# A change to a kernel

A Trainium2 kernel in raw Bass. Each change is traced through the code before it is run; then its result is given, and at the end why.

## The inputs

From the reference program:

~~~python
kernel_name = 'mk_adj_resnorm_d2_adj_r2_b4ab22'
_drawn_inputs = setup_inputs
def setup_inputs(seed: int=0):
    np.random.seed(seed)
    _w = jnp.asarray
    def _rec_inputs():
        import jax
        import jax.numpy as jnp
        _gk = jax.random.key(seed)
        x = -0.0002928 + 1 * jax.random.normal(jax.random.fold_in(_gk, 1), (8, 1024, 128), jnp.float32)
        _w = (1.0 + jnp.arange(1024, dtype=jnp.float32)) ** (-0.5)
        _w = _w / _w.mean()
        _pij = jnp.clip(0.00390625 * _w[:, None] * _w[None, :], 0.0, 1.0)
        _a = jax.random.uniform(jax.random.fold_in(_gk, 2), (1024, 1024)) < _pij
        adj = _a.astype(jnp.int32)
        return (x, adj)
    x, adj = _rec_inputs()
    def _L0_gnn_setup():
        import jax, jax.numpy as jnp
        import numpy as np
        NEG_BIG = -9000000000000000.0
        key = jax.random.key(seed)
        k1, k2, k3, k4 = jax.random.split(key, 4)
        bs, N, Fin, Fout = (8, 1024, 128, 128)
        x = jax.random.normal(k1, (bs, N, Fin), dtype=jnp.float32)
        adj = jax.random.randint(k2, (N, N), 0, 2, dtype=jnp.int32)
        W = jax.random.normal(k3, (Fin, Fout), dtype=jnp.float32) * (1.414 / np.sqrt(Fin))
        a = jax.random.normal(k4, (2 * Fout, 1), dtype=jnp.float32) * 0.1
        return {'x': x, 'adj': adj, 'W': W, 'a': a}
    _L0_gnn_all = _L0_gnn_setup()
    _L0_gnn_in = {k: v for k, v in _L0_gnn_all.items() if k in ('W', 'a')}
    del _L0_gnn_all
    def _L1_gnn_setup():
        import jax, jax.numpy as jnp
        import numpy as np
        ALPHA = 0.2
        EPS = 1e-06
        key = jax.random.key(seed)
        ks = jax.random.split(key, 8)
        B, N, D, H = (2, 1024, 128, 8)
        dh = D // H
        x = jax.random.normal(ks[0], (B, N, D), dtype=jnp.float32)
        adj = jax.random.randint(ks[1], (N, N), 0, 2, dtype=jnp.int32)
        adj = jnp.maximum(adj, jnp.eye(N, dtype=jnp.int32))
        p = jax.random.uniform(ks[2], (B, N, N), dtype=jnp.float32)
        prior = p / jnp.sum(p, axis=-1, keepdims=True)
        W = jax.random.normal(ks[3], (H, D, dh), dtype=jnp.float32) * (1.0 / np.sqrt(D))
        a_src = jax.random.normal(ks[4], (H, dh), dtype=jnp.float32) * (1.0 / np.sqrt(dh))
        a_dst = jax.random.normal(ks[5], (H, dh), dtype=jnp.float32) * (1.0 / np.sqrt(dh))
        beta_tilde = jnp.ones((), dtype=jnp.float32)
        W_out = jax.random.normal(ks[6], (D, D), dtype=jnp.float32) * (1.0 / np.sqrt(D))
        return {'x': x, 'adj': adj, 'prior': prior, 'W': W, 'a_src': a_src, 'a_dst': a_dst, 'beta_tilde': beta_tilde, 'W_out': W_out}
    _L1_gnn_all = _L1_gnn_setup()
    _L1_gnn_in = {k: v for k, v in _L1_gnn_all.items() if k in ('W', 'a_src', 'a_dst', 'beta_tilde', 'W_out')}
    del _L1_gnn_all
    return {'x': x, 'adj': adj, 'L0_gnn_W': _L0_gnn_in['W'], 'L0_gnn_a': _L0_gnn_in['a'], 'L1_gnn_W': _L1_gnn_in['W'], 'L1_gnn_a_src': _L1_gnn_in['a_src'], 'L1_gnn_a_dst': _L1_gnn_in['a_dst'], 'L1_gnn_beta_tilde': _L1_gnn_in['beta_tilde'], 'L1_gnn_W_out': _L1_gnn_in['W_out']}
def setup_inputs(seed=0):
    import zlib
    import numpy as np
    out = dict(_drawn_inputs(seed))
    spreads = {}
    factors = {}
    for name, (base, spread) in spreads.items():
        noise = np.random.default_rng([zlib.crc32(name.encode()), seed]).standard_normal(out[name].shape)
        drawn = base * np.exp(spread * noise) if base else spread * noise
        out[name] = jnp.asarray(drawn.astype(out[name].dtype))
    for name, factor in factors.items():
        out[name] = (out[name] * factor).astype(out[name].dtype)
    return out
~~~

## The kernel

This version passes the check below. Parts that the changes do not touch are left out, as marked.

~~~python
import concourse.bass as bass
from concourse import mybir
from contextlib import ExitStack
F32 = mybir.dt.float32
BF16 = mybir.dt.bfloat16
U8 = mybir.dt.uint8
FP8 = mybir.dt.float8e4
I32 = mybir.dt.int32
ALU = mybir.AluOpType
ACT = mybir.ActivationFunctionType
AX = mybir.AxisListType
RMAX = bass.bass_isa.ReduceOp.max
P = 128
BS, N, D, H = 8, 1024, 128, 8
NT = N // P
DH = D // H
NH = BS * H
KW = DH + 1
VW = 2 * KW
SLOPE = 0.2
LN_EPS = 1e-5
LOG_EPS = 1e-6
STEEP = 2.0 ** 60
EDGE_SHIFT = 5
EDGE_BYTE = 1 << EDGE_SHIFT
EDGE = 0.125
AC = (5, 6)
ACT_ELU, ACT_X1T, ACT_PROJ = 1, 2, 5
DVE_PROJ, DVE_FIN = 5, 6
PE_X1T = 3
class Links:
    def __init__(self, eng, sem, per):
        self.eng, self.sem, self.per = eng, sem, per
    def begin(self, b):
        self.b, self.k = b, 0
    def link(self, ins):
        self.k += 1
        ins.then_inc(self.sem, 1)
        self.eng.wait_ge(self.sem, self.b * self.per + self.k)
    def end(self):
        assert self.k == self.per, (self.k, self.per)
def gnn_kernel(nc, x, adj, w0, a0, w1, a_src, a_dst, beta, w_out, out):
    ctx = ExitStack()
    with ctx:
        def sb(name, shape, dt=F32, where=ctx):
            return where.enter_context(nc.sbuf_tensor(name, shape, dt))
        def sem(name):
            return ctx.enter_context(nc.semaphore(name))
        x1_dram = nc.dram_tensor("x1_scratch", (BS, N, D), F32, kind="Internal").ap()
        es_dram = nc.dram_tensor("es_scratch", (NH, N), F32, kind="Internal").ap()
# ... lines 51 to 53 left out
        Gt = sb("Gt", [P, NT, N], FP8)
# ... lines 55 to 57 left out
        Wa1 = sb("Wa1", [P, P])
        W1 = sb("W1", [P, D + 2 * H])
        WoT = sb("WoT", [P, D])
        xp = sb("xp", [P, NT, BS * D])
# ... lines 62 to 65 left out
        BD = sb("BD", [P, NT, NH, 2])
# ... lines 67 to 85 left out
        idle_v = sb("idle_v", [P, 1])
        L0 = ExitStack()
        Pt = [sb(f"Pt{q}", [P, NT, N], F32, L0) for q in range(2)]
        xin = [sb(f"xin{q}", [P, NT, D], F32, L0) for q in range(2)]
        xres0 = [sb(f"xres0{q}", [P, NT, D], F32, L0) for q in range(2)]
        hA = [sb(f"hA{q}", [P, NT, D + 1], F32, L0) for q in range(2)]
        x1b = sb("x1b", [P, NT, D], F32, L0)
        xT = sb("xT", [P, N], F32, L0)
        x1T = sb("x1T", [P, N], F32, L0)
        Rb = sb("Rb", [P, N], F32, L0)
        hp = sb("hp", [P, NT, D], F32, L0)
        et = sb("et", [P, NT, D], F32, L0)
        es_row = sb("es_row", [H, N], F32, L0)
        csx = [sb(f"csx_{q}", [P, 1], F32, L0) for q in range(2)]
        csx1 = sb("csx_l1", [P, 1], F32, L0)
        s2c = sb("s2c", [P, NT], F32, L0)
        s2p = sb("s2p", [P, NT], F32, L0)
        smax = sb("smax", [P, 4], F32, L0)
        bd = [sb(f"bd{q}", [P, 3 * NT], F32, L0) for q in range(2)]
        adj_in = [Pt[1][:, s, :].bitcast(I32) for s in range(4)]
        Gi = [Pt[1][:, 4, s * 512:(s + 1) * 512].bitcast(BF16) for s in range(2)]
# ... lines 107 to 113 left out
        a1r = Pt[1][:, 6, 2 * P:3 * P]
        L0.close()
        C = [sb(f"C{q}", [P, NT, N], U8) for q in range(2)]
        srow = [sb(f"srow{q}", [P, N]) for q in range(4)]
        Hm = [sb(f"Hm{q}", [P, NT, N], FP8) for q in range(2)]
        V = [sb(f"V{q}", [P, NT, VW, 3]) for q in range(4)]
# ... lines 120 to 125 left out
        XT = ctx.enter_context(nc.psum_tensor("XT", [P, 1024], F32))
        HH = ctx.enter_context(nc.psum_tensor("HH", [P, 3, 512], F32))
        OUT = ctx.enter_context(nc.psum_tensor("OUT", [P, 3, 512], F32))
# ... lines 129 to 131 left out
        TP = XT
        OPb = [HH[:, 2, :], OUT[:, 2, :]]
        def third(t, w):
            return [(t[:, 0:2, 0:3 * w].rearrange("p k (t w) -> p k t w", w=w), 0, 6),
                    (t[:, 2, 0:2 * w].rearrange("p (t w) -> p t w", w=w), 6, 8)]
        adj_ld = [sem(f"adj_ld{s}") for s in range(4)]
        w_ld, const_ok = sem("w_ld"), sem("const_ok")
        gi_ok, gT_ps, gt_ok, gtn_ok = sem("gi_ok"), sem("gT_ps"), sem("gt_ok"), sem("gtn_ok")
# ... lines 140 to 145 left out
        h_ok, mx_ok, gmx_ok, s2_ok, bd_lnk, R_ok = [sem(n) for n in
            ("h_ok", "mx_ok", "gmx_ok", "s2_ok", "bd_lnk", "R_ok")]
        relu_ok, P_ok, out_ps, out_rd, min_ok, elu_ok = [sem(n) for n in
            ("relu_ok", "P_ok", "out_ps", "out_rd", "min_ok", "elu_ok")]
        rs_ok, rs1_ok = sem("rs_ok"), sem("rs1_ok")
        mv_ok, x1_ok, x1_st, x1T_ps, x1T_ok = [sem(n) for n in
            ("mv_ok", "x1_ok", "x1_st", "x1T_ps", "x1T_ok")]
        xp_ps, xp_ok, ed_ok, es_ps, es_ok, es_st = [sem(n) for n in
            ("xp_ps", "xp_ok", "ed_ok", "es_ps", "es_ok", "es_st")]
        f_lnk, m_lnk, n_lnk, p_lnk, pf_lnk, pm_lnk = [sem(n) for n in
            ("f_lnk", "m_lnk", "n_lnk", "p_lnk", "pf_lnk", "pm_lnk")]
# ... lines 157 to 169 left out
        N_W = 8
        def l0_steps(eng, body):
            body(0, 0, 0)
            body(1, 1, 0)
            with eng.Fori(0, (BS - 4) // 2) as t:
                body(t * 2 + 2, 0, t + 1)
                body(t * 2 + 3, 1, t + 1)
            body(BS - 2, 0, BS // 2 - 1)
            body(BS - 1, 1, BS // 2 - 1)
        def is_first(b):
            return isinstance(b, int) and b == 0
        def before(b, n):
            return isinstance(b, int) and b < n
        def is_last(b):
            return isinstance(b, int) and b == BS - 1
        block = ctx.enter_context(nc.Block())
        @block.sync
        def _(sp):
# ... lines 188 to 202 left out
            for q in range(2):
                sp.dma_start(xres0[q][:], x_t[q]).then_inc(xr0_ld[q], 16)
            def load_in(b, q):
                sp.wait_ge(xT_ps, b + 1)
                sp.dma_start(xin[q][:], x_t[bass.ds(b + 2, 1)].rearrange("o p t d -> (o p) t d")
                             if not isinstance(b, int) else x_t[b + 2]).then_inc(xin_ld[q], 16)
            def load_res(b, q):
                sp.dma_start(xres0[q][:], x_t[bass.ds(b + 2, 1)].rearrange("o p t d -> (o p) t d")
                             if not isinstance(b, int) else x_t[b + 2]).then_inc(xr0_ld[q], 16)
            def store_es(b):
                sp.wait_ge(es_ok, b + 1)
                sp.dma_start(es_dram[bass.ds(b * H, H), :], es_row[:]).then_inc(es_st, 16)
            def store_x1(b):
                sp.wait_ge(x1_ok, b + 1)
                sp.dma_start(x1_t[bass.ds(b, 1)].rearrange("o p t d -> (o p) t d")
                             if not isinstance(b, int) else x1_t[b], x1b[:]).then_inc(x1_st, 16)
            def step(b, q):
                if not (isinstance(b, int) and b >= BS - 2):
                    load_in(b, q)
                if not before(b, 2):
                    store_es(b - 2)
                if not is_first(b):
                    store_x1(b - 1)
                    if not is_last(b):
                        load_res(b - 1, 1 - q)
# ... lines 228 to 237 left out
            def load_row(b, h):
                n = b * H + h
                if not (isinstance(b, int) and n < 4):
                    sp.wait_ge(ccmp_a, n - 3)
                    sp.wait_ge(ccmp_v, n - 3)
                sp.dma_start(srow[h % 4][:], es_dram[bass.ds(n, 1), :].rearrange("o n -> (o n)")
                             .partition_broadcast(P)).then_inc(srow_ld[h % 4], 16)
                sp.dma_start(cmph[h % 4][:].rearrange("p k t -> p (k t)"),
                             cmps[:, bass.ds(n, 1), :, :].rearrange("p o k t -> p (o k t)")).then_inc(srow_ld[h % 4], 16)
# ... lines 247 to 258 left out
        def _(pool):
# ... lines 260 to 278 left out
            pm = Links(pool, pm_lnk, 1)
            def front(b):
                pf.begin(b)
                pool.wait_ge(mx_ok, b + 1)
                if not is_first(b):
                    pool.wait_ge(R_ok, b)
                pool.tensor_tensor(idle[:], lneps[:, 0:1], lneps[:, 0:1], ALU.add)
                pf.link(pool.partition_all_reduce(smax[:, 1:2], smax[:, 0:1], P, RMAX))
                pool.tensor_tensor(smax[:, 2:3], smax[:, 1:2], rslope[:], ALU.mult).then_inc(gmx_ok, 1)
                pf.end()
            def rsqrt(links, b, ready, done):
                links.begin(b)
                pool.wait_ge(ready, b + 1)
                links.link(pool.tensor_tensor(rstd_e[:], mv[:, :, 1], lneps[:], ALU.add))
                pool.tensor_tensor(rstd[:], rstd_e[:], mhalf[:], ALU.pow).then_inc(done, 1)
                links.end()
# ... lines 295 to 298 left out
            def step(b, q, _):
                if not is_last(b):
                    front(b + 1)
                if not is_first(b):
                    rsqrt(pm, b - 1, mv_ok, rs_ok)
# ... lines 304 to 309 left out
            def values(b, h):
# ... lines 311 to 323 left out
                w = v[:].rearrange("p t f k -> p (t f) k")
                vl.link(pool.tensor_tensor(w[:, :, 1], w[:, :, 0], hi[:, :, 0], ALU.subtract))
                pool.tensor_tensor(w[:, :, 2], w[:, :, 1], hi[:, :, 1], ALU.subtract).then_inc(V_ok, 1)
                vl.end()
            pt = Links(pool, pt_lnk, 1)
            def l1_batch(b):
                for h in range(H):
                    values(b, h)
                    if h == 4 and not is_first(b):
                        rsqrt(pt, b - 1, mv1_ok, rs1_ok)
            l1_batch(0)
# ... lines 335 to 338 left out
        def _(act):
# ... lines 340 to 342 left out
            def chain(ins, k):
                ins.then_inc(lp_lnk, 1)
                act.wait_ge(lp_lnk, k)
# ... lines 346 to 348 left out
            chain(a.activation(tiny[:, 3:4], lp[:], ACT.Relu, bias=0.0), 4)
            chain(a.activation(tiny[:, 5:6], tiny[:, 4:5], ACT.Ln, bias=1.0 + LOG_EPS), 5)
            def negate_mask(t0, t1):
                a.activation(GtN[:, t0:t1, :], Gt[:, t0:t1, :], ACT.Copy, scale=-1.0, saturate=False)\
                 .then_inc(gtn_ok, 1)
            bdl = Links(act, bd_lnk, 3)
            def front(b, q):
                act.wait_ge(xT_ps, b + 1)
                a.activation(xT[:], XT[:], ACT.Copy, accum_out=csx[q][:]).then_inc(xT_ok, 1)
                act.wait_ge(mx_ok, b + 1)
                for v, t0, t1 in third(HH, D + 1):
                    last = a.activation(hA[q][:, t0:t1, 0:D] if t0 else
                                        hA[q][:, t0:t1, 0:D].rearrange("p (k t) d -> p k t d", k=2),
                                        v[..., 0:D], ACT.Copy)
                last.then_inc(h_ok, 1)
                act.wait_ge(s2_ok, b + 1)
                bdl.begin(b)
                bdl.link(a.activation(bd[q][:, 0:NT], s2p[:], ACT.Exp))
                bdl.link(a.activation(bd[q][:, NT:2 * NT], s2p[:], ACT.Exp, scale=SLOPE))
                bdl.link(a.activation(bd[q][:, 2 * NT:], bd[q][:, NT:2 * NT], ACT.Copy, scale=-1.0))
                bdl.end()
                act.wait_ge(s1_ps, b + 1)
                act.wait_ge(gmx_ok, b + 1)
                a.activation(Rb[:], XT[:], ACT.Exp, scale=1.0 - SLOPE, bias=smax[:, 2:3]).then_inc(R_ok, 1)
            def scores(b, q, between):
                act.wait_ge(R_ok, b + 1)
                if not (isinstance(b, int) and b < 2):
                    act.wait_ge(out_ps, b - 1)
                for c in range(NT):
                    a.activation(Pt[q][:, c, :], Rb[:], ACT.Relu, scale=bd[q][:, c:c + 1],
                                 bias=bd[q][:, 2 * NT + c:2 * NT + c + 1]).then_inc(relu_ok, 1)
                    if between and c in between:
                        between[c]()
            def copy_x1T(b):
                act.wait_ge(x1T_ps, b + 1)
                a.activation(x1T[:], XT[:], ACT.Copy, accum_out=csx1[:]).then_inc(x1T_ok, 1)
            def copy_proj(b):
                act.wait_ge(ed_ok, b + 1)
                for v, t0, t1 in third(HH, D + 2 * H):
                    o = xp[:, t0:t1, bass.ds(b * D, D)]
                    last = a.activation(o if t0 else o.rearrange("p (k t) d -> p k t d", k=2),
                                        v[..., 0:D], ACT.Copy)
                last.then_inc(xp_ok, 1)
                act.wait_ge(es_ps, b + 1)
                if not is_first(b):
                    act.wait_ge(es_st, b * 16)
                a.activation(es_row[:], XT[0:H, :], ACT.Copy).then_inc(es_ok, 1)
            def elu(b):
                act.wait_ge(min_ok, b + 1)
                a.activation(et[:], et[:], ACT.Exp).then_inc(elu_ok, 1)
            def step(b, q, _):
                if not is_last(b):
                    front(b + 1, 1 - q)
                between = {}
                if not is_first(b):
                    between[ACT_ELU] = lambda: elu(b - 1)
                if not before(b, 2):
                    between[ACT_X1T] = lambda: copy_x1T(b - 2)
                    between[ACT_PROJ] = lambda: copy_proj(b - 2)
                if is_last(b):
                    for c in sorted(between):
                        between[c]()
                else:
                    scores(b + 1, 1 - q, between)
            front(0, 0)
            scores(0, 0, None)
            act.wait_ge(gt_ok, NT)
            act.wait_ge(w_ok, 1)
            act.wait_ge(gT_ps, NT)
            l0_steps(act, step)
            def compare(b, h):
                n = b * H + h
                act.wait_ge(srow_ld[h % 4], (b * 2 + h // 4 + 1) * 32)
                if not (isinstance(b, int) and n < 2):
                    act.wait_ge(hm_ok, n - 1)
                for c in range(AC[h % 2]):
                    last = a.activation(C[h % 2][:, c, :], srow[h % 4][:], ACT.Sigmoid, scale=STEEP,
                                        bias=cmph[h % 4][:, 0, c:c + 1])
                last.then_inc(ccmp_a, 1)
            for k in range(2):
                compare(0, k)
                negate_mask(k * 4, k * 4 + 4)
            copy_x1T(BS - 2)
            copy_proj(BS - 2)
            elu(BS - 1)
            copy_x1T(BS - 1)
            copy_proj(BS - 1)
# ... lines 436 to 439 left out
            def copy_hT(b):
                act.wait_ge(hT_ps, b + 1)
                a.activation(hT[:], TP[:], ACT.Copy).then_inc(hT_ok, 1)
            def store_y(b):
                act.wait_ge(y_ok, b + 1)
                act.dma_start(out_t[b] if isinstance(b, int) else
                              out_t[bass.ds(b, 1)].rearrange("o p t d -> (o p) t d"), yout[:]).then_inc(y_st, 16)
            def load_res(b):
                act.dma_start(xres[:], x1_t[b] if isinstance(b, int) else
                              x1_t[bass.ds(b, 1)].rearrange("o p t d -> (o p) t d")).then_inc(xres_ld, 16)
            def l1_batch(b):
                for h in range(2 if is_first(b) else 0, H):
                    compare(b, h)
                    if h == 3 and not is_first(b):
                        copy_hT(b - 1)
                if is_first(b):
                    act.wait_ge(x1_st, 16 * BS)
                else:
                    store_y(b - 1)
                load_res(b)
# ... lines 460 to 466 left out
        def _(dve):
# ... lines 468 to 470 left out
            for k, (vec, col) in enumerate(((adb, D), (asb, D + H))):
                v.tensor_tensor(wprod[:, k * D:(k + 1) * D], W1[:, 0:D], vec, ALU.mult)
            v.tensor_copy(a1r, a1c[:, 0:1].to_broadcast([P, P])).then_inc(z_lnk, 1)
            dve.wait_ge(z_lnk, 1)
            v.tensor_reduce(W1[:, D:D + 2 * H], wprod.rearrange("p (h f) -> p h f", f=DH), AX.X, ALU.add)
            dve.wait_ge(wT_ps, 1)
            v.tensor_copy(w0T, XT[:, 0:P])
            v.tensor_copy(WoT[:], XT[:, P:2 * P])
            v.tensor_copy(W0[:, 0:D], wraw).then_inc(wT_ok, 1)
            dve.wait_ge(wa_ps, 1)
            v.tensor_copy(Wa1[:], XT[:, 2 * P:3 * P])
            v.tensor_copy(W0[:, D:D + 1], XT[:, 3 * P:3 * P + 1]).then_inc(z_lnk, 1)
            dve.wait_ge(lp_lnk, 5)
            v.tensor_tensor(tiny[:, 6:7], tiny[:, 2:3], tiny[:, 3:4], ALU.add).then_inc(z_lnk, 1)
            dve.wait_ge(z_lnk, 3)
            v.tensor_tensor(lp[:], tiny[:, 6:7], tiny[:, 5:6], ALU.mult).then_inc(w_ok, 1)
            def mask_copy(t):
                dve.wait_ge(gT_ps, t + 1)
                v.tensor_copy(Gt[:, :, t * P:(t + 1) * P],
                              OUT[:, t % 2, :].bitcast(BF16).rearrange("p (c i) -> p c i", c=NT), saturate=False).then_inc(gt_ok, 1)
            def mask_all():
                for t in range(NT):
                    dve.wait_ge(adj_ld[t % 4], 16 * (t // 4 + 1))
                    if t >= 2:
                        dve.wait_ge(gT_ps, t - 1)
                    v.tensor_scalar(Gi[t % 2], adj_in[t % 4], 0, EDGE, ALU.is_gt, ALU.mult).then_inc(gi_ok, 1)
                    if t >= 1:
                        mask_copy(t - 1)
                mask_copy(NT - 1)
                dve.wait_ge(deg_ps, 1)
                dve.wait_ge(pad_ok, 1)
                v.tensor_scalar(emptyb[0:1, :], XT[0:1, :], 0.0, EDGE, ALU.is_equal, ALU.mult).then_inc(empty_ok, 1)
            def three_parts(links, src, rest, hi, mid, lo):
                links.link(v.tensor_copy(hi, src))
                links.link(v.tensor_tensor(rest, src, hi, ALU.subtract))
                links.link(v.tensor_copy(mid, rest))
                return v.tensor_tensor(lo, rest, mid, ALU.subtract)
            fl = Links(dve, f_lnk, 4)
            pl = Links(dve, p_lnk, 3)
            ml = Links(dve, m_lnk, 1)
            nl = Links(dve, n_lnk, 3)
            def front(b, q):
                fl.begin(b)
                dve.wait_ge(h_ps, b + 1)
                if not is_first(b):
                    dve.wait_ge(gmx_ok, b)
                for hv, t0, t1 in third(HH, D + 1):
                    s = s2c[:, t0:t1]
                    last = v.tensor_copy(s if t0 else s.rearrange("p (k t) -> p k t", k=2), hv[..., D])
                if not (isinstance(b, int) and b < 2):
                    dve.wait_ge(out_ps, b - 1)
                else:
                    dve.wait_ge(pad_ok, 1)
                cr = crow0[q][0:1, :, 0:D]
                fl.link(three_parts(fl, cs0_ps, csr[:], cr[:, 0], cr[:, 1], cr[:, 2]))
                v.tensor_reduce(smax[:, 0:1], s2c[:], AX.X, ALU.max).then_inc(mx_ok, 1)
                dve.wait_ge(gmx_ok, b + 1)
                if not is_first(b):
                    dve.wait_ge(R_ok, b)
                v.tensor_scalar(s2p[:], s2c[:], smax[:, 1:2], None, ALU.subtract).then_inc(s2_ok, 1)
                fl.end()
            def scores(b, q, between):
                for c in range(NT):
                    if between and c in between:
                        between[c]()
                    dve.wait_ge(relu_ok, b * NT + c + 1)
                    v.scalar_tensor_tensor(Pt[q][:, c, :], Pt[q][:, c, :], bd[q][:, NT + c:NT + c + 1],
                                           Gt[:, c, :].bitcast(U8), ALU.add, ALU.mult).then_inc(P_ok, 1)
            def layernorm_stats(links, y, done):
                for t in range(NT):
                    last = v.bn_stats(stats[:, t, :], y[:, t, :])
                links.link(last)
                v.tensor_copy(idle_v[:], lneps[:, 0:1])
                for t in range(NT):
                    last = v.bn_aggr(mv[:, t, :], stats[:, t, :])
                last.then_inc(done, 1)
            def divide(b):
                ml.begin(b)
                dve.wait_ge(out_ps, b + 1)
                for o, t0, t1 in third(OUT, D + 1):
                    r = rden[:, t0:t1]
                    last = v.reciprocal(r if t0 else r.rearrange("p (k t) -> p k t", k=2), o[..., D])
                ml.link(last)
                if not is_first(b):
                    dve.wait_ge(x1_ok, b)
                for o, t0, t1 in third(OUT, D + 1):
                    if t0:
                        last = v.tensor_tensor(hp[:, t0:t1, :], o[..., 0:D],
                                               rden[:, t0:t1].unsqueeze(2).to_broadcast([P, t1 - t0, D]), ALU.mult)
                    else:
                        v.tensor_tensor(hp[:, 0:6, :].rearrange("p (k t) d -> p k t d", k=2), o[..., 0:D],
                                        rden[:, 0:6].rearrange("p (k t) -> p k t", k=2).unsqueeze(3)
                                        .to_broadcast([P, 2, 3, D]), ALU.mult)
                last.then_inc(out_rd, 1)
                dve.wait_ge(out_rd, b + 1)
                v.tensor_scalar(et[:], hp[:], 0.0, None, ALU.min).then_inc(min_ok, 1)
                ml.end()
            def finish(b, q, half):
                nl.begin(b)
                dve.wait_ge(xr0_ld[q], (half + 1) * 16)
                nl.link(v.scalar_tensor_tensor(hp[:], hp[:], 0.0, xres0[q][:], ALU.max, ALU.add))
                dve.wait_ge(elu_ok, b + 1)
                nl.link(v.scalar_tensor_tensor(hp[:], et[:], -1.0, hp[:], ALU.add, ALU.add))
                layernorm_stats(nl, hp, mv_ok)
                nl.end()
            def layernorm_scale(dst, y):
                for t in range(NT):
                    last = v.tensor_scalar(dst[:, t, :], y[:, t, :], mv[:, t, 0:1], rstd[:, t:t + 1],
                                           ALU.subtract, ALU.mult)
                return last
            def normalise(b):
                dve.wait_ge(rs_ok, b + 1)
                if not is_first(b):
                    dve.wait_ge(x1_st, b * 16)
                    dve.wait_ge(x1T_ps, b)
                layernorm_scale(x1b, hp).then_inc(x1_ok, 1)
            def proj(b):
                pl.begin(b)
                dve.wait_ge(xp_ps, b + 1)
                for hv, t0, t1 in third(HH, D + 2 * H):
                    for k in range(2):
                        o = edes[:, t0:t1, k, bass.ds(b * H, H)]
                        v.tensor_copy(o if t0 else o.rearrange("p (k t) h -> p k t h", k=2),
                                      hv[..., D + k * H:D + (k + 1) * H])
                if is_first(b):
                    dve.wait_ge(pad_ok, 2)
                c3 = [csum3[0:1, bass.ds(b * H, H), KW:VW - 1, k] for k in range(3)]
                three_parts(pl, cs1_ps.rearrange("o (h f) -> o h f", h=H),
                            csr[:].rearrange("o (h f) -> o h f", h=H), *c3).then_inc(ed_ok, 1)
                edn = edes[:, :, 0, bass.ds(b * H, H)].rearrange("p t e -> p e t")
                v.tensor_scalar(cmps[:, bass.ds(b * H, H), 0, :], edn, STEEP, None, ALU.mult)
                v.tensor_scalar(cmps[:, bass.ds(b * H, H), 1, :], edn, -1.0, None, ALU.mult).then_inc(cmp_ok, 1)
                pl.end()
            def step(b, q, half):
                if not is_last(b):
                    front(b + 1, 1 - q)
                between = {}
                if not before(b, 2):
                    between[DVE_PROJ] = lambda: proj(b - 2)
                if not is_first(b):
                    between[DVE_FIN] = lambda: finish(b - 1, 1 - q, half + q - 1)
                if is_last(b):
                    for c in sorted(between):
                        between[c]()
                else:
                    scores(b + 1, 1 - q, between)
                if not is_first(b):
                    normalise(b - 1)
                if is_last(b):
                    compare(0, 0)
                    compare(0, 1)
                divide(b)
            def compare(b, h):
                n = b * H + h
                dve.wait_ge(srow_ld[h % 4], (b * 2 + h // 4 + 1) * 32)
                if not (isinstance(b, int) and n < 2):
                    dve.wait_ge(hm_ok, n - 1)
                for c in range(AC[h % 2], NT):
                    last = v.tensor_scalar(C[h % 2][:, c, :], srow[h % 4][:], cmph[h % 4][:, 1, c:c + 1], None,
                                           ALU.is_gt)
                last.then_inc(ccmp_v, 1)
            front(0, 0)
            mask_all()
            scores(0, 0, None)
            l0_steps(dve, step)
            proj(BS - 2)
            finish(BS - 1, 1, BS // 2 - 1)
            normalise(BS - 1)
            proj(BS - 1)
            dve.wait_ge(cmp_ok, BS)
            v.tensor_reduce(m64[:], edes[:, :, 0, :].rearrange("p t e -> p e t"), AX.X, ALU.max).then_inc(ed_mx, 1)
            dve.wait_ge(ed_gmx, 1)
            mb = M64[:].unsqueeze(1).to_broadcast([P, NT, NH])
            v.tensor_tensor(edp[:], edes[:, :, 0, :], mb, ALU.subtract)
            v.tensor_tensor(esm[:], edes[:, :, 1, :], mb, ALU.add).then_inc(edp_ok, 1)
            dve.wait_ge(bexp_ok, 1)
            dve.wait_ge(out_ps, BS)
            v.tensor_scalar(BD[:, :, :, 1], Dexp[:], -1.0, None, ALU.mult).then_inc(head_ok, 1)
            kl = Links(dve, k_lnk, 3)
            tl = Links(dve, t_lnk, 1)
            def mask(b, h):
                n = b * H + h
                dve.wait_ge(ccmp_a, n + 1)
                dve.wait_ge(ccmp_v, n + 1)
                if not (isinstance(b, int) and n < 2):
                    dve.wait_ge(hd_ps, n - 1)
                v.scalar_tensor_tensor(Hm[h % 2][:].rearrange("p t n -> p (t n)").bitcast(I32),
                                       C[h % 2][:].rearrange("p t n -> p (t n)").bitcast(I32), EDGE_SHIFT,
                                       Gt[:].rearrange("p t n -> p (t n)").bitcast(I32),
                                       ALU.logical_shift_left, ALU.bitwise_and).then_inc(hm_ok, 1)
            def parts(b, h):
                n = b * H + h
                dve.wait_ge(hd_ps, n + 1)
                if h == 0 and not is_first(b):
                    dve.wait_ge(hc_ok, b)
                v.tensor_reduce(Sb[:, :, h, :].rearrange("p (k t) c -> p k t c", k=2),
                                acc[h % 2][:, :, 0:4 * VW * 3].rearrange("p k (t c s) -> p k t c s", s=3, c=VW),
                                AX.X, ALU.add).then_inc(red_ok, 1)
            def combine(b):
                kl.begin(b)
# ... lines 671 to 694 left out
            def normalise1(b):
                dve.wait_ge(rs1_ok, b + 1)
                layernorm_scale(yout, yout).then_inc(y_ok, 1)
            def l1_batch(b):
                for h in range(1, H + 1):
# ... lines 700 to 704 left out
                    parts(b, h - 1)
                    if h == 4 and not is_first(b):
                        finish1(b - 1)
                    if h == 5 and not is_first(b):
                        normalise1(b - 1)
                combine(b)
# ... lines 711 to 718 left out
        def _(pe):
            mm = nc.tensor.matmul
            pe.wait_ge(const_ok, 1)
            pe.wait_ge(w_ld, 16 * N_W)
            nc.tensor.transpose(XT[:, 0:P], wraw, ident[:])
            nc.tensor.transpose(XT[:, P:2 * P], woraw, ident[:]).then_inc(wT_ps, 1)
            pe.wait_ge(wT_ok, 1)
            mm(XT[:, 2 * P:3 * P], w0T, a1r, start=True, stop=True)
            mm(XT[:, 3 * P:3 * P + 1], w0T, a1c[:, 1:2], start=True, stop=True).then_inc(wa_ps, 1)
            def tile(t, ps, w):
                return ps[:, t // 3, (t % 3) * w:(t % 3 + 1) * w]
            def transpose_x(b, q, half):
                pe.wait_ge(xin_ld[q], (half + 1) * 16)
                if not before(b, 4):
                    pe.wait_ge(es_ok, b - 3)
                    pe.wait_ge(xp_ok, b - 3)
                if not is_first(b):
                    pe.wait_ge(R_ok, b)
                    pe.wait_ge(h_ok, b)
                for t in range(NT):
                    last = nc.tensor.transpose(XT[:, t * P:(t + 1) * P], xin[q][:, t, :], ident[:])
                last.then_inc(xT_ps, 1)
            def front(b, q):
                pe.wait_ge(xT_ok, b + 1)
                mm(cs0_ps, csx[q][:], W0[:, 0:D], start=True, stop=True)
                for t in range(NT):
                    last = mm(tile(t, HH, D + 1), xT[:, t * P:(t + 1) * P], W0[:], start=True, stop=True)
                last.then_inc(h_ps, 1)
                for k in range(2):
                    last = mm(XT[:, k * 512:(k + 1) * 512], Wa1[:], xT[:, k * 512:(k + 1) * 512],
                              start=True, stop=True)
                last.then_inc(s1_ps, 1)
            def products(b, q, t0, t1):
                if t0 == 0:
                    pe.wait_ge(P_ok, (b + 1) * NT)
                    pe.wait_ge(h_ok, b + 1)
                    if not is_first(b):
                        pe.wait_ge(out_rd, b)
                for t in range(t0, t1):
                    o = tile(t, OUT, D + 1)
                    for c in range(NT):
                        mm(o, Pt[q][:, c, t * P:(t + 1) * P], hA[q][:, c, :], start=c == 0, stop=False)
                    for k in range(3):
                        last = mm(o, emptyb[:, t * P:(t + 1) * P], crow0[q][:, k, :], start=False, stop=k == 2)
                if t1 == NT:
                    last.then_inc(out_ps, 1)
            def transpose_x1(b, fronts):
                pe.wait_ge(x1_ok, b + 1)
                pe.wait_ge(R_ok, fronts)
                pe.wait_ge(h_ok, fronts)
                if not is_first(b):
                    pe.wait_ge(es_ok, b)
                    pe.wait_ge(xp_ok, b)
                for t in range(NT):
                    last = nc.tensor.transpose(XT[:, t * P:(t + 1) * P], x1b[:, t, :], ident[:])
                last.then_inc(x1T_ps, 1)
            def proj(b):
                pe.wait_ge(x1T_ok, b + 1)
                mm(cs1_ps, csx1[:], W1[:, 0:D], start=True, stop=True)
                for t in range(NT):
                    last = mm(tile(t, HH, D + 2 * H), x1T[:, t * P:(t + 1) * P], W1[:], start=True, stop=True)
                last.then_inc(xp_ps, 1)
                for k in range(2):
                    last = mm(XT[0:H, k * 512:(k + 1) * 512], W1[:, D + H:D + 2 * H],
                              x1T[:, k * 512:(k + 1) * 512], start=True, stop=True)
                last.then_inc(es_ps, 1)
            def step(b, q, half):
                if not is_last(b):
                    transpose_x(b + 1, 1 - q, half + q)
                products(b, q, 0, 1)
                if not is_last(b):
                    front(b + 1, 1 - q)
                products(b, q, 1, PE_X1T)
                if not before(b, 2):
                    transpose_x1(b - 2, BS if is_last(b) else b + 2)
                products(b, q, PE_X1T, PE_X1T + 1)
                if not before(b, 2):
                    proj(b - 2)
                products(b, q, PE_X1T + 1, NT)
            pe.wait_ge(w_ok, 1)
            transpose_x(0, 0, 0)
            front(0, 0)
            for t in range(NT):
                pe.wait_ge(gi_ok, t + 1)
                if t >= 2:
                    pe.wait_ge(gt_ok, t - 1)
                for c in range(NT):
                    last = nc.tensor.transpose(OUT[:, t % 2, :].bitcast(BF16)[:, c * P:(c + 1) * P],
                                               Gi[t % 2][:, c * P:(c + 1) * P], identb[:])
                last.then_inc(gT_ps, 1)
            pe.wait_ge(gt_ok, NT)
            pe.wait_ge(R_ok, 1)
            for k in range(2):
                for c in range(NT):
                    last = mm(XT[0:1, k * 512:(k + 1) * 512], ones_col[:], Gt[:, c, k * 512:(k + 1) * 512],
                              start=c == 0, stop=c == NT - 1)
            last.then_inc(deg_ps, 1)
            pe.wait_ge(empty_ok, 1)
            l0_steps(pe, step)
            for b in (BS - 2, BS - 1):
                transpose_x1(b, BS)
                proj(b)
            pe.wait_ge(head_ok, 1)
            pe.wait_ge(es_ok, BS)
            pe.wait_ge(xp_ok, BS)
            pe.wait_ge(out_rd, BS)
            pe.wait_ge(gtn_ok, 2)
            def head(b, h):
                n = b * H + h
                pe.wait_ge(hm_ok, n + 1)
                pe.wait_ge(V_ok, n + 1)
                if not (isinstance(b, int) and n < 2):
                    pe.wait_ge(red_ok, n - 1)
                hi = V[h % 4][:].bitcast(BF16).rearrange("p t f (k u) -> p t (f k) u", u=2)[:, :, :, 1]
                csn = csum3[:, bass.ds(n, 1), :, :].rearrange("p o f k -> p (o f k)")
                W3 = VW * 3
                for t in range(NT):
                    o = acc[h % 2][:, t // 4, (t % 4) * W3:(t % 4 + 1) * W3]
                    od = o[:, W3 // 2:]
                    mm(o, emptyb[:, t * P:(t + 1) * P], csn, start=True, stop=False)
                    for c in range(NT):
                        mm(o, Hm[h % 2][:, c, t * P:(t + 1) * P], hi[:, c, :], start=False, stop=False)
                    for c in range(NT):
                        last = mm(od, GtN[:, c, t * P:(t + 1) * P], hi[:, c, W3 // 2:], start=False,
                                  stop=c == NT - 1)
                last.then_inc(hd_ps, 1)
            def transposes(b):
                pe.wait_ge(hc_ok, b + 1)
                for t in range(NT):
                    last = nc.tensor.transpose(TP[:, t * P:(t + 1) * P], hc[:, t, :], ident[:])
                last.then_inc(hT_ps, 1)
            def out_proj(b):
                pe.wait_ge(hT_ok, b + 1)
                if not is_first(b):
                    pe.wait_ge(op_rd, b)
                for t in range(NT):
                    last = mm(OPb[t // 4][:, (t % 4) * D:(t % 4 + 1) * D], hT[:, t * P:(t + 1) * P], WoT[:],
                              start=True, stop=True)
                last.then_inc(op_ps, 1)
            def l1_batch(b):
                for h in range(1, H):
                    head(b, h)
                    if not is_first(b):
                        if h == 1:
                            transposes(b - 1)
                        if h == 3:
                            out_proj(b - 1)
                if not is_last(b):
                    head(b + 1, 0)
# ... lines 868 to 874 left out
_INS = ['x', 'adj', 'L0_gnn_W', 'L0_gnn_a', 'L1_gnn_W', 'L1_gnn_a_src', 'L1_gnn_a_dst', 'L1_gnn_beta_tilde',
        'L1_gnn_W_out']
def kernel(**inputs):
# ... lines 878 to 883 left out
    for name in _INS:
# ... lines 885 to 888 left out
        args.append(nc.dram_tensor(f"in_{name}_dram", a.shape, _mybir.dt.from_np(a.dtype), kind="ExternalInput").ap())
    out = nc.dram_tensor("out_0_dram", (BS, N, D), F32, kind="ExternalOutput").ap()
# ... lines 891 to 894 left out
~~~

## The check

Each version is built for the chip and then run in the instruction-level simulator with its race detector on. The run must end, and the outputs must be finite and agree with the reference within bounds. A version can fail by a data race, a semaphore race, a deadlock, NaN or inf, wrong values, a read of memory that it has not written, or a refusal by the build. The simulator fills memory that was never written with NaN and refuses most reads of bytes that still belong to an earlier tile. The race detector takes semaphore waits and drains, with what follows from them, as order. Queue order serves between TensorE's matmuls and transposes, except in the row-tile case below; on another engine it does not order a compute instruction's write after an earlier compute instruction's read, whatever the distance. It also counts as data races, when nothing orders them, two engines on one PSUM bank and 32-partition quadrant, reads included; two matmuls from different row tiles of one tiling mode into one bank and quadrant; and two Pool instructions in which different Q7 cores both read or both write the same 16 partitions, the cores being counted from each operand's start partition. A wait on an engine's compute instruction covers its earlier compute instructions. Most reads of SBUF or PSUM bytes last written under another tensor's name are refused, padding included.

## Change 1, to the kernel above

~~~diff
--- before.py
+++ after.py
@@ -25,8 +25,8 @@
 EDGE_BYTE = 1 << EDGE_SHIFT
 EDGE = 0.125
 AC = (5, 6)
-ACT_ELU, ACT_X1T, ACT_PROJ = 1, 2, 5
-DVE_PROJ, DVE_FIN = 5, 6
+ACT_X1T, ACT_PROJ = 2, 5
+DVE_NORM, DVE_PROJ = 2, 5
 PE_X1T = 3
 class Links:
     def __init__(self, eng, sem, per):
@@ -91,9 +91,8 @@
         hA = [sb(f"hA{q}", [P, NT, D + 1], F32, L0) for q in range(2)]
         x1b = sb("x1b", [P, NT, D], F32, L0)
         xT = sb("xT", [P, N], F32, L0)
-        x1T = sb("x1T", [P, N], F32, L0)
         Rb = sb("Rb", [P, N], F32, L0)
-        hp = sb("hp", [P, NT, D], F32, L0)
+        hp = [sb(f"hp{q}", [P, NT, D], F32, L0) for q in range(2)]
         et = sb("et", [P, NT, D], F32, L0)
         es_row = sb("es_row", [H, N], F32, L0)
         csx = [sb(f"csx_{q}", [P, 1], F32, L0) for q in range(2)]
@@ -352,15 +351,18 @@
                 a.activation(GtN[:, t0:t1, :], Gt[:, t0:t1, :], ACT.Copy, scale=-1.0, saturate=False)\
                  .then_inc(gtn_ok, 1)
             bdl = Links(act, bd_lnk, 3)
-            def front(b, q):
+            def copy_xT(b, q):
                 act.wait_ge(xT_ps, b + 1)
                 a.activation(xT[:], XT[:], ACT.Copy, accum_out=csx[q][:]).then_inc(xT_ok, 1)
+            def front(b, q):
                 act.wait_ge(mx_ok, b + 1)
                 for v, t0, t1 in third(HH, D + 1):
                     last = a.activation(hA[q][:, t0:t1, 0:D] if t0 else
                                         hA[q][:, t0:t1, 0:D].rearrange("p (k t) d -> p k t d", k=2),
                                         v[..., 0:D], ACT.Copy)
                 last.then_inc(h_ok, 1)
+                if not before(b, 2):
+                    elu(b - 2)
                 act.wait_ge(s2_ok, b + 1)
                 bdl.begin(b)
                 bdl.link(a.activation(bd[q][:, 0:NT], s2p[:], ACT.Exp))
@@ -381,7 +383,7 @@
                         between[c]()
             def copy_x1T(b):
                 act.wait_ge(x1T_ps, b + 1)
-                a.activation(x1T[:], XT[:], ACT.Copy, accum_out=csx1[:]).then_inc(x1T_ok, 1)
+                a.activation(xT[:], XT[:], ACT.Copy, accum_out=csx1[:]).then_inc(x1T_ok, 1)
             def copy_proj(b):
                 act.wait_ge(ed_ok, b + 1)
                 for v, t0, t1 in third(HH, D + 2 * H):
@@ -400,18 +402,21 @@
                 if not is_last(b):
                     front(b + 1, 1 - q)
                 between = {}
-                if not is_first(b):
-                    between[ACT_ELU] = lambda: elu(b - 1)
                 if not before(b, 2):
                     between[ACT_X1T] = lambda: copy_x1T(b - 2)
                     between[ACT_PROJ] = lambda: copy_proj(b - 2)
                 if is_last(b):
+                    elu(b - 1)
                     for c in sorted(between):
                         between[c]()
                 else:
                     scores(b + 1, 1 - q, between)
+                if not (isinstance(b, int) and b >= BS - 2):
+                    copy_xT(b + 2, q)
+            copy_xT(0, 0)
             front(0, 0)
             scores(0, 0, None)
+            copy_xT(1, 1)
             act.wait_ge(gt_ok, NT)
             act.wait_ge(w_ok, 1)
             act.wait_ge(gT_ps, NT)
@@ -497,6 +502,7 @@
                     if t >= 1:
                         mask_copy(t - 1)
                 mask_copy(NT - 1)
+            def empty_rows():
                 dve.wait_ge(deg_ps, 1)
                 dve.wait_ge(pad_ok, 1)
                 v.tensor_scalar(emptyb[0:1, :], XT[0:1, :], 0.0, EDGE, ALU.is_equal, ALU.mult).then_inc(empty_ok, 1)
@@ -544,46 +550,46 @@
                 for t in range(NT):
                     last = v.bn_aggr(mv[:, t, :], stats[:, t, :])
                 last.then_inc(done, 1)
-            def divide(b):
+            def divide(b, q):
                 ml.begin(b)
                 dve.wait_ge(out_ps, b + 1)
                 for o, t0, t1 in third(OUT, D + 1):
                     r = rden[:, t0:t1]
                     last = v.reciprocal(r if t0 else r.rearrange("p (k t) -> p k t", k=2), o[..., D])
                 ml.link(last)
-                if not is_first(b):
-                    dve.wait_ge(x1_ok, b)
                 for o, t0, t1 in third(OUT, D + 1):
                     if t0:
-                        last = v.tensor_tensor(hp[:, t0:t1, :], o[..., 0:D],
+                        last = v.tensor_tensor(hp[q][:, t0:t1, :], o[..., 0:D],
                                                rden[:, t0:t1].unsqueeze(2).to_broadcast([P, t1 - t0, D]), ALU.mult)
                     else:
-                        v.tensor_tensor(hp[:, 0:6, :].rearrange("p (k t) d -> p k t d", k=2), o[..., 0:D],
+                        v.tensor_tensor(hp[q][:, 0:6, :].rearrange("p (k t) d -> p k t d", k=2), o[..., 0:D],
                                         rden[:, 0:6].rearrange("p (k t) -> p k t", k=2).unsqueeze(3)
                                         .to_broadcast([P, 2, 3, D]), ALU.mult)
                 last.then_inc(out_rd, 1)
                 dve.wait_ge(out_rd, b + 1)
-                v.tensor_scalar(et[:], hp[:], 0.0, None, ALU.min).then_inc(min_ok, 1)
+                if not is_first(b):
+                    dve.wait_ge(n_lnk, b * 3)
+                v.tensor_scalar(et[:], hp[q][:], 0.0, None, ALU.min).then_inc(min_ok, 1)
                 ml.end()
             def finish(b, q, half):
                 nl.begin(b)
                 dve.wait_ge(xr0_ld[q], (half + 1) * 16)
-                nl.link(v.scalar_tensor_tensor(hp[:], hp[:], 0.0, xres0[q][:], ALU.max, ALU.add))
+                nl.link(v.scalar_tensor_tensor(hp[q][:], hp[q][:], 0.0, xres0[q][:], ALU.max, ALU.add))
                 dve.wait_ge(elu_ok, b + 1)
-                nl.link(v.scalar_tensor_tensor(hp[:], et[:], -1.0, hp[:], ALU.add, ALU.add))
-                layernorm_stats(nl, hp, mv_ok)
+                nl.link(v.scalar_tensor_tensor(hp[q][:], et[:], -1.0, hp[q][:], ALU.add, ALU.add))
+                layernorm_stats(nl, hp[q], mv_ok)
                 nl.end()
             def layernorm_scale(dst, y):
                 for t in range(NT):
                     last = v.tensor_scalar(dst[:, t, :], y[:, t, :], mv[:, t, 0:1], rstd[:, t:t + 1],
                                            ALU.subtract, ALU.mult)
                 return last
-            def normalise(b):
+            def normalise(b, q):
                 dve.wait_ge(rs_ok, b + 1)
                 if not is_first(b):
                     dve.wait_ge(x1_st, b * 16)
                     dve.wait_ge(x1T_ps, b)
-                layernorm_scale(x1b, hp).then_inc(x1_ok, 1)
+                layernorm_scale(x1b, hp[q]).then_inc(x1_ok, 1)
             def proj(b):
                 pl.begin(b)
                 dve.wait_ge(xp_ps, b + 1)
@@ -604,22 +610,21 @@
             def step(b, q, half):
                 if not is_last(b):
                     front(b + 1, 1 - q)
+                if not is_first(b):
+                    finish(b - 1, 1 - q, half + q - 1)
                 between = {}
                 if not before(b, 2):
                     between[DVE_PROJ] = lambda: proj(b - 2)
                 if not is_first(b):
-                    between[DVE_FIN] = lambda: finish(b - 1, 1 - q, half + q - 1)
+                    between[DVE_NORM] = lambda: normalise(b - 1, 1 - q)
                 if is_last(b):
-                    for c in sorted(between):
+                    for c in sorted(between, reverse=True):
                         between[c]()
+                    compare(0, 0)
+                    compare(0, 1)
                 else:
                     scores(b + 1, 1 - q, between)
-                if not is_first(b):
-                    normalise(b - 1)
-                if is_last(b):
-                    compare(0, 0)
-                    compare(0, 1)
-                divide(b)
+                divide(b, q)
             def compare(b, h):
                 n = b * H + h
                 dve.wait_ge(srow_ld[h % 4], (b * 2 + h // 4 + 1) * 32)
@@ -631,11 +636,12 @@
                 last.then_inc(ccmp_v, 1)
             front(0, 0)
             mask_all()
-            scores(0, 0, None)
+            dve.wait_ge(gt_ok, NT)
+            scores(0, 0, {4: empty_rows})
             l0_steps(dve, step)
             proj(BS - 2)
             finish(BS - 1, 1, BS // 2 - 1)
-            normalise(BS - 1)
+            normalise(BS - 1, 1)
             proj(BS - 1)
             dve.wait_ge(cmp_ok, BS)
             v.tensor_reduce(m64[:], edes[:, :, 0, :].rearrange("p t e -> p e t"), AX.X, ALU.max).then_inc(ed_mx, 1)
@@ -731,15 +737,17 @@
                 pe.wait_ge(xin_ld[q], (half + 1) * 16)
                 if not before(b, 4):
                     pe.wait_ge(es_ok, b - 3)
-                    pe.wait_ge(xp_ok, b - 3)
                 if not is_first(b):
                     pe.wait_ge(R_ok, b)
-                    pe.wait_ge(h_ok, b)
                 for t in range(NT):
                     last = nc.tensor.transpose(XT[:, t * P:(t + 1) * P], xin[q][:, t, :], ident[:])
                 last.then_inc(xT_ps, 1)
             def front(b, q):
                 pe.wait_ge(xT_ok, b + 1)
+                if not is_first(b):
+                    pe.wait_ge(h_ok, b)
+                if not before(b, 4):
+                    pe.wait_ge(xp_ok, b - 3)
                 mm(cs0_ps, csx[q][:], W0[:, 0:D], start=True, stop=True)
                 for t in range(NT):
                     last = mm(tile(t, HH, D + 1), xT[:, t * P:(t + 1) * P], W0[:], start=True, stop=True)
@@ -776,25 +784,25 @@
                 pe.wait_ge(x1T_ok, b + 1)
                 mm(cs1_ps, csx1[:], W1[:, 0:D], start=True, stop=True)
                 for t in range(NT):
-                    last = mm(tile(t, HH, D + 2 * H), x1T[:, t * P:(t + 1) * P], W1[:], start=True, stop=True)
+                    last = mm(tile(t, HH, D + 2 * H), xT[:, t * P:(t + 1) * P], W1[:], start=True, stop=True)
                 last.then_inc(xp_ps, 1)
                 for k in range(2):
                     last = mm(XT[0:H, k * 512:(k + 1) * 512], W1[:, D + H:D + 2 * H],
-                              x1T[:, k * 512:(k + 1) * 512], start=True, stop=True)
+                              xT[:, k * 512:(k + 1) * 512], start=True, stop=True)
                 last.then_inc(es_ps, 1)
             def step(b, q, half):
                 if not is_last(b):
-                    transpose_x(b + 1, 1 - q, half + q)
-                products(b, q, 0, 1)
-                if not is_last(b):
                     front(b + 1, 1 - q)
-                products(b, q, 1, PE_X1T)
+                products(b, q, 0, PE_X1T)
                 if not before(b, 2):
                     transpose_x1(b - 2, BS if is_last(b) else b + 2)
                 products(b, q, PE_X1T, PE_X1T + 1)
                 if not before(b, 2):
                     proj(b - 2)
-                products(b, q, PE_X1T + 1, NT)
+                products(b, q, PE_X1T + 1, NT - 1)
+                if not (isinstance(b, int) and b >= BS - 2):
+                    transpose_x(b + 2, q, half + 1)
+                products(b, q, NT - 1, NT)
             pe.wait_ge(w_ok, 1)
             transpose_x(0, 0, 0)
             front(0, 0)
@@ -814,6 +822,7 @@
                               start=c == 0, stop=c == NT - 1)
             last.then_inc(deg_ps, 1)
             pe.wait_ge(empty_ok, 1)
+            transpose_x(1, 1, 0)
             l0_steps(pe, step)
             for b in (BS - 2, BS - 1):
                 transpose_x1(b, BS)
~~~

### Trace

**Step 1. The diff in order.**
- Constants: `ACT_ELU` and `DVE_FIN` go; `DVE_NORM = 2`, `DVE_PROJ = 5`.
- Buffers: `x1T` (4 KiB per partition) goes; `hp` becomes two buffers (+4 KiB). The total is unchanged.
- - ACT: `copy_xT` is split from `front`; `elu(b - 2)` moves into `front`; `copy_x1T` writes `xT`; `copy_xT(b + 2, q)` ends each step but the last two.
- DVE: `empty_rows` is split from `mask_all`; `divide`, `finish` and `normalise` use `hp[q]`; `divide` loses `wait_ge(x1_ok, b)` and gains `wait_ge(n_lnk, b * 3)`.
- DVE step: `finish(b - 1)` runs right after `front(b + 1)`; `normalise(b - 1)` runs inside `scores` at c = 2; the last step reverses its order. `gt_ok` is awaited before `scores(0)`.
- PE: the `h_ok` and `xp_ok` waits move from `transpose_x` to `front`; `proj` reads `xT`; `transpose_x(b + 2)` precedes the last product tile; `transpose_x(1)` joins the prologue.

**Step 2. Prologue: can it stall?**
DVE runs `front(0)`, `mask_all`, then `scores(0, 0, {4: empty_rows})`. `empty_rows` waits for `deg_ps`, which PE produces after `gt_ok` 8 and `R_ok` 1. ACT's `front(0)` raises `R_ok` from `s2_ok`, `s1_ps` and `gmx_ok`, none of which needs the scores. PE then waits for `empty_ok` and runs `transpose_x(1, 1, 0)`, so XT is overwritten after DVE's read. ACT's `copy_xT(1, 1)` awaits `xT_ps` 2. `Gt` is read by `scores(0)` only after `dve.wait_ge(gt_ok, NT)`. No cycle here.

**Step 3. Shared `xT`.**
Take step b = 4. PE's `front(5)` reads `xT` and raises `s1_ps` to 6. ACT's `front(5)` awaits `s1_ps` 6 before its `copy_x1T(2)` overwrites `xT`. PE's `proj(2)` reads it after `x1T_ok` 3 and raises `es_ps` to 3; ACT's `copy_proj(2)` awaits that before `copy_xT(6)`. In steps 0 and 1 the `s1_ps` wait alone separates consecutive copies. At the tail, `copy_proj(5)` and `copy_proj(6)` await `es_ps` before the next `copy_x1T`. The three `accum_out` buffers follow the same chain. Every reader finishes first.

**Step 4. XT and HH in PSUM.**
`transpose_x(b + 2)` at b = 4 waits for `es_ok` 3, so the es read of `proj(2)` is finished, and for `R_ok` 6, so the score read is finished. `proj(2)` itself wrote XT after `x1T_ok` 3. HH: `front(5)` awaits `h_ok` 5 and `xp_ok` 2; `transpose_x1(2)` awaits `h_ok` 6 before `proj(2)` writes HH. DVE's HH reads precede `mx_ok` or `ed_ok`, which ACT awaits before `h_ok` and `xp_ok`. These bank orders hold.

**Step 5. Middle-trip cycles and counts, b = 4.**
PE's `front(5)` needs `xT_ok` 6, from the end of ACT step 3. DVE's `front(5)` needs `h_ps` 6. ACT's `elu(3)` needs `min_ok` 4, from DVE's `divide(3)`. DVE's `finish(3)` needs `elu_ok` 4, which ACT raises before awaiting `s2_ok` 6. `normalise(3)` at c = 2 needs `x1T_ps` 3; `transpose_x1(2)` needs earlier scores, `R_ok` 6, `h_ok` 6, `x1_ok` 3, `es_ok` 2 and `xp_ok` 2. `proj(2)` at c = 5 needs `xp_ps` 3, reached through ACT's copy after relu 2. No cycle. The `xin_ld` count for `transpose_x(2, 0, 1)` is 32, two loads into slot 0.

**Step 6. Removed `wait_ge(x1_ok, b)` in `divide`.**
Does the write of `hp[q]` race with `normalise(b - 2)`'s read? At b = 4, `out_ps` 5 comes from PE's last product, after `transpose_x1(2)` waited for `x1_ok` 3. At b = 7, `transpose_x1(5)` waited for `x1_ok` 6. `dve.wait_ge(out_ps, b + 1)` carries this order. The `et` rewrite awaits `n_lnk` 3b; three links per `finish` make that the right number, and its last link follows the `et` read.

**Step 7. `finish` after `divide`, ordinary trips.**
The last access in `divide(b - 1)` is
`v.tensor_scalar(et[:], hp[q][:], 0.0, None, ALU.min).then_inc(min_ok, 1)`,
a read of `hp`. The first instruction of `finish(b - 1)` is
`nl.link(v.scalar_tensor_tensor(hp[q][:], hp[q][:], 0.0, ...))`,
a write of that same buffer. Both are on DVE, so this write after a read needs a wait. For b = 1..6, `front(b + 1)` lies between, and its `fl.link` calls await DVE instructions issued after the `tensor_scalar`, covering it. Those trips are ordered.

**Step 8. The same pair at b = 7.**
`step(7, 1, 3)` skips `front` through `if not is_last(b)`. The next DVE call is `finish(6, 0, 3)`, directly after `divide(6, 0)` ended step 6. Between the `tensor_scalar` reading `hp[0]` and the write to `hp[0]` there is one wait: `dve.wait_ge(xr0_ld[0], 64)`.

Could that load carry the order? The fourth load into `xres0[0]` is x[6], issued in SP step 5 by `load_res(4, 0)` after `x1_ok` 5. It depends on `normalise(4)`, which precedes `divide(6)`, so it says nothing of the read. `wait_ge(elu_ok, 7)`, which would follow `min_ok` 7, comes only after the write. The `ml.link` and `out_rd` waits inside `divide(6)` lie before the read. The link after the first `finish` instruction waits for the write itself.

Before the change, `sorted(between)` put `proj(5)` first, and its `pl` links awaited later DVE instructions. Now `finish(6)` stands ahead of `proj(5)`, so that cover is gone. The Trainium skill warns that the VectorE pipeline flush is not a data-visibility fence, and the check takes no queue order on this engine for a write after a read. The pair is unordered on every schedule.

**Step 9. Remaining places.**
The post-loop `finish(7, 1, 3)` follows `proj(6)`, whose `pl` links cover `divide(7)`. `mv` in `finish(6)` is rewritten after the `nl` links, which cover `normalise(5)`. Compares in the last step still follow `divide(6)`'s `out_ps` 7. Some later-layer allocations are left out; their overlap with the shifted buffers cannot be settled, and the verdict does not need it.

**Step 10. Weighing.**
The earlier trips build and proceed without a stall, and values would probably be right because both instructions stream the same elements in order. The one certain fault is in the last layer-0 step: the in-place write of `hp[0]` by `finish(6)` against the `et` read in `divide(6)`. The forecast is a data race reported on `hp0`.

Verdict before the run: it fails with a data race (chance of passing: 7 in 100).

### Result

The version passed the check.

## Why change 1 passed

A near version failed with a data race:

~~~text
RaceCondition: Single-core race (core 0)
READ(Gt) without proper synchronization with prior op WRITE(Gt) which is DVE instruction #34, but this READ is only synchronized with DVE instructions through #33.
Prior Instruction I-1296 : DVE TensorCopy wait:S[gT_ps]>=7 out=[dt.float8e4@Gt_set+768:[[8192, 128], [1024, 8], [1, 128]]] in=[dt.bfloat16@OUT_set:[[3072, 128], [1, 1024]]]  update:S[gt_ok]++1
[cut]
~~~

From that version to this one:

~~~diff
--- before.py
+++ after.py
@@ -637,4 +637,5 @@
             front(0, 0)
             mask_all()
+            dve.wait_ge(gt_ok, NT)
             scores(0, 0, {4: empty_rows})
             l0_steps(dve, step)
~~~

The place most exposed was the first layer's mask. In the earlier kernel `mask_all` had `dve.wait_ge(deg_ps, 1)` after its last mask copy, and PE issues those degree matmuls only after `pe.wait_ge(gt_ok, NT)`, so DVE could not start `scores(0, 0, ...)` before all eight mask copies were done. The change moves that wait to c = 4 through `empty_rows`. The new `dve.wait_ge(gt_ok, NT)` takes over the order for c = 0..3.

The near version lacks that line. Its message names DVE #34, a TensorCopy into `Gt_set+768` with `wait:S[gT_ps]>=7`, which is `mask_copy(6)` (6 × 128 = 768). Sync reaches only #33: `mask_copy(7)` waits for `gT_ps` 8, PE's eighth transposes wait for `gi_ok` 8, and that increment is the `Gi` write just before `mask_copy(6)`. The reader is cut from the message; it is likely the first `scores(0)` instruction, whose `Gt[:, 0, :]` spans all columns.

The deciding rule comes from the message: queue order on DVE does not by itself order a read after a write. The VectorE page says so of two consecutive instructions, as `mask_copy(7)` and the first `scores(0)` instruction are. For #34, with `mask_copy(7)` in between, the page's measurement found one intervening DVE op enough to remove the stale read, so there the message decides, not the page.

Sharing `xT` holds through `s1_ps` and `es_ps`, and `hp[q]` reuse through `x1_ok`, which PE awaits before `out_ps`.

The trace in hindsight. Step 8 went wrong in turning an absent wait into a certain report: "The pair is unordered on every schedule." The passing version has that pair unchanged: `divide(6, 0)` reads `hp[0]` for `et`, then `finish(6, 0, 3)` writes it after only `xr0_ld[0]` 64. No printed wait covers the read, and the check as stated would count it, yet the run reported nothing. Why is not shown by the code or the result; that the write is in place, reading the same bytes itself, is a possible reason, not run separately.

The step also leaned on the wrong passage. The page's measured warning concerns a read after a write, whereas this is a write after a read; the same page says that the next op waits for the pipe to empty, but also that a next op which is not held starts earlier. The pass does not settle the chip for this pair. Step 10 repeats the error in calling this pair "the one certain fault" and forecasting a report on `hp0`.

Step 2 did quote the deciding `gt_ok` wait, but in one sentence, without noting that it replaces the order the moved `deg_ps` wait had given.

To carry over. When a block holding a cross-engine wait is moved later on a VectorE queue, list the earlier writes that the wait also covered, and check that each read now ahead of it has its own wait for the last of those writes.
